# A change to a kernel

A Trainium2 kernel in raw Bass. Each change is traced through the code before it is run; then its result is given, and at the end why.

## The inputs

From the reference program:

~~~python
kernel_name = 'mk_xattn_ffn_d2_seqx_r4_d5cd06'
~~~

The reference program's inputs, by name, type and shape:

~~~text
x: float32 [2, 1024, 256]
ctx_768: float32 [2, 77, 192]
L0_xattn_Wq: float32 [256, 512]
L0_xattn_Wk: float32 [192, 512]
L0_xattn_Wv: float32 [192, 512]
L0_xattn_Wo: float32 [512, 256]
L0_xattn_bo: float32 [256]
L0_ffn_q_w: float32 [256, 256]
L0_ffn_q_b: float32 [256]
L0_ffn_k_w: float32 [256, 128]
L0_ffn_k_b: float32 [128]
L0_ffn_v_w: float32 [256, 128]
L0_ffn_v_b: float32 [128]
L0_ffn_o_w: float32 [256, 256]
L0_ffn_o_b: float32 [256]
L0_ffn_router_w: float32 [256, 8]
L0_ffn_router_b: float32 [8]
L0_ffn_w1: float32 [8, 256, 512]
L0_ffn_b1: float32 [8, 512]
L0_ffn_w2: float32 [8, 512, 256]
L0_ffn_b2: float32 [8, 256]
L1_xattn_Wq: float32 [256, 256]
L1_xattn_bq: float32 [256]
L1_xattn_Wkv: float32 [512, 192]
L1_xattn_bkv: float32 [512]
L1_xattn_Wo: float32 [256, 256]
L1_xattn_bo: float32 [256]
L1_ffn_ln1_g: float32 [256]
L1_ffn_ln1_b: float32 [256]
L1_ffn_w1: float32 [1024, 256]
L1_ffn_b1: float32 [1024]
L1_ffn_ln2_g: float32 [1024]
L1_ffn_ln2_b: float32 [1024]
L1_ffn_w2: float32 [256, 1024]
L1_ffn_b2: float32 [256]
~~~

## The kernel

This version passes the check below. Parts that the changes do not touch are left out, as marked.

~~~python
from contextlib import ExitStack
import concourse.bass as bass
import numpy as np
from concourse import mybir
F32 = mybir.dt.float32
F32R = mybir.dt.float32r
BF16 = mybir.dt.bfloat16
U32 = mybir.dt.uint32
ALU = mybir.AluOpType
ACT = mybir.ActivationFunctionType
AX = mybir.AxisListType
P = 128
BATCH, SEQ, DIM = 2, 1024, 256
TILES = BATCH * SEQ // P
PAIRS = TILES // 2
TILES_PER_BATCH = SEQ // P
KD = DIM // P
CTX, CDIM = 77, 192
# ... lines 19 to 21 left out
HJ = GH * CTX
HALF = HJ // 2
HJT = (HJ + P - 1) // P
HJR = HJ - (HJT - 1) * P
class Scope:
    def __init__(self, nc, ctx, tag):
        self.nc, self.ctx, self.tag, self.sems = nc, ctx, tag, []
        ctx.callback(self.clear)
    def sb(self, name, shape, dt=F32):
        return self.ctx.enter_context(self.nc.sbuf_tensor(f"{self.tag}_{name}", shape, dt))
    def ps(self, name, shape, dt=F32):
        return self.ctx.enter_context(self.nc.psum_tensor(f"{self.tag}_{name}", shape, dt))
    def sem(self, name):
        self.sems.append(self.nc.alloc_semaphore(f"{self.tag}_{name}"))
        return self.sems[-1]
# ... lines 37 to 39 left out
LEAD = 3
def has(t):
    return t + 1 + LEAD
def two_ago(t):
    return t - 1 + LEAD
def one_ago(t):
# ... lines 46 to 51 stand in the diff
    head = (lag + 1) // 2
    for i in range(2 * head):
# ... lines 54 to 67 left out
def phase_xattn0(nc, X, stats, prefetch, set_up, ident, x_loaded, x, ctxT, WqT, Wk, Wv, Wo, bo, mask2, identd):
    with ExitStack() as ctx:
        m = Scope(nc, ctx, "xa0")
        R = 4
# ... lines 72 to 76 left out
        wo = m.sb("wo", [P, R, DIM])
        bo_sb = m.sb("bo", [P, DIM])
        mask = m.sb("mask", [P, 2])
        kblk = m.sb("kblk", [P, BATCH, R, pair])
        vblk = m.sb("vblk", [P, BATCH, R, HJ])
        G = m.sb("G", [P, BATCH, KD, HJ])
        U = m.sb("U", [P, BATCH, HJT, DIM])
# ... lines 84 to 93 left out
        ps_x = m.ps("ps_x", [P, 512])
        ps_s = m.ps("ps_s", [P, 2, 2, 512])
        ps_p = m.ps("ps_p", [P, 2, 512])
        ps_o = m.ps("ps_o", [P, 512])
        kv_in, w_in, bo_in, zeroed = m.sem("kv_in"), m.sem("w_in"), m.sem("bo_in"), m.sem("zeroed")
        prep_pe, prep_dve, prep_act = m.sem("prep_pe"), m.sem("prep_dve"), m.sem("prep_act")
# ... lines 100 to 102 left out
        exped, summed, inverted, weighted = m.sem("exped"), m.sem("summed"), m.sem("inverted"), m.sem("weighted")
        pturned, pT_in, projected = m.sem("pturned"), m.sem("pT_in"), m.sem("projected")
        biased, added, s_next = m.sem("biased"), m.sem("added"), m.sem("s_next")
        KV_LOADS, LOADS, BO_LOADS = 7, 3, 2
# ... lines 107 to 112 stand in the diff
            for k, (at, rows) in enumerate(((0, P), (P, C2))):
                sp.dma_start(ctx_sb[0:rows, k, :], ctxT[at:at + rows, :]).then_inc(kv_in, 16)
                sp.dma_start(wk[0:rows, k, :], Wk[at:at + rows, :]).then_inc(kv_in, 16)
                sp.dma_start(wv[0:rows, k, :], Wv[at:at + rows, :]).then_inc(kv_in, 16)
# ... lines 117 to 125 left out
        def _(pe):
# ... lines 127 to 135 left out
            for b in range(BATCH):
                for k in range(KD):
                    n = b * KD + k
                    pe.wait_ge(prep_dve, 1)
                    pe.wait_ge(prep_dve, 2)
                    if n >= 2:
                        pe.wait_ge(prep_act, n - 1)
                    for r in range(R):
                        mm = pe.matmul(ps_s[:, n % 2, r // 2, (r % 2) * pair:(r % 2 + 1) * pair],
# ... lines 145 to 165 stand in the diff
                    pe.wait_ge(shifted, two_ago(t))
                    for half in range(2):
# ... lines 168 to 172 left out
                if live(i):
                    t = i
                    pe.wait_ge(normed, has(t))
                    pe.wait_ge(xT_in, one_ago(t))
# ... lines 177 to 182 stand in the diff
                    pe.wait_ge(pT_in, one_ago(t))
                    for j in range(HJT):
                        rows = U_rows(j)
                        mm = pe.transpose(ps_p[0:rows, j // 4, (j % 4) * P:(j % 4 + 1) * P],
                                          pr[:, s, j * P:j * P + rows], ident[:, :])
                    mm.then_inc(pturned, 1)
                if live(i - 4):
# ... lines 190 to 192 left out
                    for j in range(HJT):
                        rows = U_rows(j)
# ... lines 195 to 263 left out
        def _(pool):
# ... lines 265 to 268 left out
            def turn(i, par):
# ... lines 270 to 273 left out
                if live(i - 2):
# ... lines 275 to 277 left out
                    pool.tensor_tensor(v, v, rc[:, s, :].unsqueeze(2).to_broadcast([P, GH, CTX]),
                                       ALU.mult).then_inc(weighted, 1)
            turns(pool, LAG, turn)
        @block.scalar
        def _(act):
            for n in range(BATCH * KD):
# ... lines 284 to 294 stand in the diff
                act.sem_inc(s, LEAD)
            def turn(i, par):
                if live(i):
                    t = i
                    act.wait_ge(turned, has(t))
# ... lines 300 to 305 stand in the diff
                    act.wait_ge(projected, two_ago(t))
                    act.activation(pT[:, s, 0:4, :].rearrange("p k n -> p (k n)"), ps_p[:, 0, :], ACT.Copy)
                    act.activation(pT[0:HJR, s, 4, :], ps_p[0:HJR, 1, 0:P], ACT.Copy).then_inc(pT_in, 1)
# ... lines 309 to 313 left out
HEADS, HD = 16, 8
GROUP = 4
GROUPS = BATCH * HEADS // GROUP
GROWS = GROUP * HD
PARTS = 3
# ... lines 319 to 321 left out
CHUNK = 512
CHUNKS = BATCH * SEQ // CHUNK
# ... lines 324 to 334 left out
        for n, (dst, value) in enumerate(((self.q[64:MAXROW, :, :, :].bitcast(F32), 0.0),
                                          (self.k[64:MAXROW, :, :, :].bitcast(F32), 0.0),
                                          (self.k[MAXROW:MAXROW + PARTS, :, :, :].bitcast(F32), two_minus_ones),
                                          (self.v[:, :, :, :, :], 0.0), (self.v[:, :, :, :, HD:HD + 1], 1.0))):
# ... lines 339 to 342 left out
        rows = bass.ds(g * GROWS, GROWS)
# ... lines 344 to 354 left out
        self.w_in = m.sem("w_in")
        self.loads = 7
    def load(self, sp, Wq, Wk, Wv, qb, kb, vb):
        for n, src in enumerate((Wq, Wk, Wv)):
# ... lines 359 to 363 left out
def phase_qkv(nc, X, stats, W, ident, identb, B, qkd):
    with ExitStack() as ctx:
        m = Scope(nc, ctx, "qkv")
        V = B.V
        w, qb_sb, kb_sb, vb_sb, w_in = W.w, W.qb, W.kb, W.vb, W.w_in
# ... lines 369 to 372 left out
        full = m.sb("full", [P, 2, 2, CHUNK])
        part = m.sb("part", [P, 2, 2, PARTS, CHUNK], BF16)
        ps_x = m.ps("ps_x", [P, KD, CHUNK])
# ... lines 376 to 381 left out
        residual, stored = m.sem("residual"), [m.sem(f"stored{n}") for n in range(2)]
        LOADS = W.loads
        STORES = 2
        scale = float(HD) ** -0.5
# ... lines 386 to 529 left out
        ps_o = m.ps("ps_o", [P, 2, 512])
# ... lines 531 to 728 left out
EXPERTS, FF = 8, 512
FT = FF // P
CT = CHUNK // P
def f32(ap):
    return ap.bitcast(F32)
# ... lines 734 to 750 stand in the diff
    with ExitStack() as ctx:
        m = Scope(nc, ctx, "moe")
        mla_hi, mla_lo = m.sb("mla_hi", [P, KD, BATCH * SEQ], F32R), m.sb("mla_lo", [P, KD, BATCH * SEQ], F32R)
        acc = m.sb("acc", [P, TILES, DIM])
        ow_sb, ob_sb, rw_sb, rb_sb, iota_sb, b2_sb, w_in = R.ow, R.ob, R.rw, R.rb, R.iota, R.b2, R.w_in
        logit = m.sb("logit", [P, TILES, EXPERTS])
# ... lines 757 to 759 left out
        big = m.sb("big", [P, TILES])
        pair = m.sb("pair", [P, TILES, 2])
        first = m.sb("first", [P, TILES, EXPERTS])
# ... lines 763 to 766 left out
        b1_sb = m.sb("b1", [P, 2, FT])
        one = m.sb("one", [P, KD])
        g = m.sb("g", [P, 2, FT, CHUNK])
# ... lines 770 to 780 stand in the diff
        w_ready, hid_made, hid_out, lo_made, out_made, out_added = (m.sem("w_ready"), m.sem("hid_made"), m.sem("hid_out"),
                                                                    m.sem("lo_made"), m.sem("out_made"), m.sem("out_added"))
        b2_added, scaled, counted, set_up = m.sem("b2_added"), m.sem("scaled"), m.sem("counted"), m.sem("set_up")
        LOADS = R.loads
        CHAIN = 13 + 2 * TILES
        SPLITS = 5
        W_LEAD, HID_LEAD, OUT_LEAD, ADD_LEAD = 2 * SPLITS, 2 * FT, CHUNKS * CT + 1, CT
        EPAIRS = EXPERTS // 2
# ... lines 789 to 794 left out
        def _(sp):
            def sums(c):
                s, b, at = c % 2, c // 2, (c % 2) * CHUNK
# ... lines 798 to 818 left out
        def _(pool):
# ... lines 820 to 826 stand in the diff
                    e = i * 2 + s
                    pool.wait_ge(raw_in[s], 48 * (i + 1))
                    pool.wait_ge(out_made, OUT_LEAD + (e - 1) * CHUNKS * CT)
# ... lines 830 to 839 left out
        def _(pe):
            pe.sem_inc(out_made, OUT_LEAD)
            def project(c):
# ... lines 843 to 848 left out
                mm.then_inc(mla_made, 1)
            def route(c):
                s = c % 2
# ... lines 852 to 861 stand in the diff
            for c in range(CHUNKS):
# ... lines 863 to 868 stand in the diff
                    at = slice(c * CHUNK, (c + 1) * CHUNK)
                    for i, (w, x) in enumerate(((w1_hi, mla_hi), (w1_lo, mla_hi), (w1_hi, mla_lo))):
                        for k in range(KD):
                            mm = pe.matmul(ps_h[f][:, :], w[:, s, k, f * P:(f + 1) * P], x[:, k, at],
                                           start=i == 0 and k == 0, stop=i == 2 and k == KD - 1)
                    mm.then_inc(hid_made, 1)
            def output(n, s, sg):
                pe.wait_ge(lo_made, (n + 1) * FT)
                for t in range(CT):
                    pe.wait_ge(out_added, n * CT + t + 1)
                    for i, (x, w) in enumerate(((g_hi, w2_hi), (g_lo, w2_hi), (g_hi, w2_lo))):
                        for f in range(FT):
                            mm = pe.matmul(ps_o[t][:, 0:DIM], x[:, sg, f, t * P:(t + 1) * P], w[:, s, f, :],
# ... lines 882 to 890 stand in the diff
                    if more or j + 1 < 2 * CHUNKS:
                        if (j + 1) % CHUNKS == 0:
                            pe.wait_ge(w_ready, W_LEAD + (e0 + (j + 1) // CHUNKS + 1) * SPLITS)
                        hidden(n + 1, (j + 1) // CHUNKS % 2, (j + 1) % CHUNKS, (j + 1) % 2)
                    output(n, j // CHUNKS, j % 2)
            expert_pairs(pe, run)
        @block.scalar
# ... lines 898 to 912 stand in the diff
            act.wait_ge(routed, CHUNKS)
            with act.Fori(0, EPAIRS) as i:
                for j in range(2 * CHUNKS):
# ... lines 916 to 922 left out
        def _(dve):
# ... lines 924 to 931 left out
            dve.wait_ge(w_in, 16 * LOADS)
            divide(1)
            for c in range(CHUNKS):
# ... lines 935 to 959 stand in the diff
            linked(dve.reciprocal(big[:, :], big[:, :]))
            linked(dve.tensor_tensor(logit[:, :, :], logit[:, :, :], big[:, :].unsqueeze(2).to_broadcast(wide), ALU.mult))
            for t in range(TILES):
                dve.max(top[:, t, :], logit[:, t, :]).then_inc(chain, 1)
# ... lines 964 to 975 left out
            for n, dst in ((0, first), (1, combine)):
                dve.tensor_tensor(dst[:, :, :], iota_sb[:, :].unsqueeze(1).to_broadcast(wide),
                                  indexf[:, :, n].unsqueeze(2).to_broadcast(wide), ALU.is_equal).then_inc(placed, 1)
                dve.wait_ge(placed, n + 1)
                linked(dve.tensor_tensor(dst[:, :, :], dst[:, :, :], pair[:, :, n].unsqueeze(2).to_broadcast(wide),
# ... lines 981 to 987 stand in the diff
                    dve.tensor_tensor(g_lo[:, sg, f, :], g[:, sg, f, :], f32(g_hi[:, sg, f, :]), ALU.subtract).then_inc(lo_made, 1)
            def add(n, e, c, last):
                weight = [combine[:, c * CT + t, bass.ds(e, 1)] for t in range(CT)]
# ... lines 991 to 1019 left out
GROUPS1 = 2
# ... lines 1021 to 1023 left out
        self.wq, self.wk, self.wv, self.wo = (m.sb(n, [P, 2, DIM]) for n in ("wq", "wk", "wv", "wo"))
# ... lines 1025 to 1027 left out
        self.w_in = m.sem("w_in")
        self.loads = 14
    def load(self, sp, ctxT, Wq, Wk, Wv, Wo, bq, bk, bv, bo, mask8):
        for k, (at, rows) in enumerate(((0, P), (P, C2))):
            for dst, src in ((self.ctx, ctxT), (self.wk, Wk), (self.wv, Wv)):
                sp.dma_start(dst[0:rows, k, :], src[at:at + rows, :]).then_inc(self.w_in, 16)
        for dst, src in ((self.bq, bq), (self.bk, bk), (self.bv, bv), (self.mask, mask8)):
            sp.dma_start(dst[:, :], src).then_inc(self.w_in, 16)
        for dst, src in ((self.wq, Wq), (self.wo, Wo)):
# ... lines 1037 to 1039 left out
def phase_xattn1(nc, X, stats, W, prefetch, ident):
    with ExitStack() as ctx:
        m = Scope(nc, ctx, "xa1")
        ctx_sb, wq, wk, wv, wo, mask, w_in = W.ctx, W.wq, W.wk, W.wv, W.wo, W.mask, W.w_in
        bq_sb, bk_sb, bv_sb, bo_sb = W.bq, W.bk, W.bv, W.bo
        kblk = m.sb("kblk", [P, BATCH, GROUPS1, HJ])
        vT = m.sb("vT", [P, BATCH, GROUPS1, HJ])
        vblk = m.sb("vblk", [P, BATCH, GROUPS1, HJT, P])
# ... lines 1048 to 1056 left out
        ps_x = m.ps("ps_x", [P, 512])
        ps_s = m.ps("ps_s", [P, GROUPS1, 2, 512])
        ps_p = m.ps("ps_p", [P, 2, 512])
        ps_o = m.ps("ps_o", [P, 512])
        prep_pe, prep_dve, prep_act = m.sem("prep_pe"), m.sem("prep_dve"), m.sem("prep_act")
# ... lines 1062 to 1065 left out
        scored, maxed, shifted, exped, summed, inverted, weighted, pturned, pT_in = (
            [m.sem(f"{n}{g}") for g in range(GROUPS1)] for n in pairs)
        s_next = m.sem("s_next")
        attended, aT_in, projected, biased, added = (m.sem("attended"), m.sem("aT_in"), m.sem("projected"),
                                                     m.sem("biased"), m.sem("added"))
        LOADS = W.loads
        LAG = 5
        def rows_of(i):
            return P if i < HJT - 1 else HJR
# ... lines 1075 to 1079 left out
        def _(pe):
            pe.wait_ge(w_in, 16 * LOADS)
            for n, w in enumerate((wk, wv)):
                for g in range(GROUPS1):
                    for k, rows in enumerate((P, C2)):
# ... lines 1085 to 1103 stand in the diff
                pe.wait_ge(weighted[g], has(t))
                pe.wait_ge(pT_in[1 - g], one_ago(t) if g == 0 else has(t))
                for j in range(HJT):
                    rows = rows_of(j)
# ... lines 1108 to 1110 left out
            def turn(i, par):
# ... lines 1112 to 1138 left out
                if live(i):
                    t = i
                    pe.wait_ge(xT_in, has(t))
                    for g in range(GROUPS1):
                        for k in range(KD):
# ... lines 1144 to 1149 stand in the diff
                    pe.wait_ge(added, one_ago(t))
                    for g in range(GROUPS1):
                        for j in range(HJT):
                            rows = rows_of(j)
# ... lines 1154 to 1156 left out
            turns(pe, LAG, turn)
        @block.vector
# ... lines 1159 to 1165 stand in the diff
                        dve.scalar_tensor_tensor(
                            out=dst[:, b, g, :].rearrange("p (h j) -> p h j", h=GH),
# ... lines 1168 to 1173 stand in the diff
                if live(i):
                    t = i
                    dve.wait_ge(turned, two_ago(t))
# ... lines 1177 to 1182 stand in the diff
                        dve.wait_ge(exped[g], has(t))
                        dve.wait_ge(weighted[g], two_ago(t))
                        dve.tensor_reduce(sm[:, s, g, :], pr[:, s, g, :].rearrange("p (h j) -> p h j", j=CTX), AX.X,
                                          ALU.add).then_inc(summed[g], 1)
                        dve.wait_ge(summed[g], has(t))
                        dve.reciprocal(rc[:, s, g, :], sm[:, s, g, :]).then_inc(inverted[g], 1)
                for g in range(GROUPS1):
                    if live(i - 1):
                        t, s = i - 1, 1 - par
                        dve.wait_ge(scored[g], has(t))
                        src = ps_s[:, g, :, 0:HALF].rearrange("p a (h j) -> p a h j", j=CTX)
# ... lines 1194 to 1213 left out
        def _(pool):
# ... lines 1215 to 1217 left out
            def turn(i, par):
# ... lines 1219 to 1225 left out
                if live(i - 1):
# ... lines 1227 to 1229 left out
                    pool.tensor_tensor(X[:, x, :], X[:, x, :], bo_sb[:, :], ALU.add).then_inc(biased, 1)
            turns(pool, LAG, turn)
        @block.scalar
# ... lines 1233 to 1245 stand in the diff
                act.wait_ge(pturned[g], has(t))
                act.wait_ge(attended, two_ago(t))
                act.activation(pT[:, s, g, 0:4, :].rearrange("p k n -> p (k n)"), ps_p[:, 0, :], ACT.Copy)
                act.activation(pT[0:HJR, s, g, 4, :], ps_p[0:HJR, 1, 0:P], ACT.Copy).then_inc(pT_in[g], 1)
# ... lines 1250 to 1252 left out
            def turn(i, par):
# ... lines 1254 to 1272 left out
                if live(i):
                    t = i
                    act.wait_ge(queried, has(t))
# ... lines 1276 to 1281 stand in the diff
POOL_B1 = 512
POOL_LN = 768
ROUND = 12582912.0
# ... lines 1285 to 1288 left out
        self.b2, self.g1, self.n1 = m.sb("b2", [P, DIM]), m.sb("g1", [P, DIM]), m.sb("n1", [P, DIM])
        self.w_in, self.v_in = m.sem("w_in"), m.sem("v_in")
        self.vloads = 12
    def load(self, sp, w1T, w2T, b1, b2, g1, n1, g2, n2):
        for n, (src, k) in enumerate(((w1T, KD), (w2T, KH))):
            sp.dma_start(self.raw[:, n, :].rearrange("p (k n) -> p k n", k=k),
                         src.rearrange("(k p) n -> p k n", p=P)).then_inc(self.w_in, 16)
        for dst, src in ((self.g1, g1), (self.n1, n1), (self.b1, b1), (self.g2, g2), (self.n2, n2), (self.b2, b2)):
            for n in range(2):
                sp.dma_start(dst[64 * n:64 * (n + 1), :], src.partition_broadcast(64)).then_inc(self.v_in, 16)
def phase_ffn(nc, X, stats, W, ident, identb, out):
    with ExitStack() as ctx:
        m = Scope(nc, ctx, "ffn")
        raw, w_in, v_in = W.raw, W.w_in, W.v_in
        b1_sb, g2_sb, n2_sb, b2_sb, g1_sb, n1_sb = W.b1, W.g2, W.n2, W.b2, W.g1, W.n1
# ... lines 1304 to 1307 left out
        wsum, wmean, winv, wfac = m.sb("wsum", [P, 2]), m.sb("wmean", [P, 2]), m.sb("winv", [P, 2]), m.sb("wfac", [P, 2])
# ... lines 1309 to 1319 left out
        amax, ainv, fac = m.sb("amax", [P, TILES]), m.sb("ainv", [P, TILES]), m.sb("fac", [P, TILES])
        ps_t = m.ps("ps_t", [P, 2, 1024], BF16)
        ps_y = m.ps("ps_y", [P, 2, HID])
# ... lines 1323 to 1328 left out
        first = {n: m.sem(f"first_{n}") for n in names + ("gelued", "y_full", "y_rest")}
        second = {n: m.sem(f"second_{n}") for n in names}
        biased, stored, rest_ln = m.sem("biased"), m.sem("stored"), m.sem("rest_ln")
# ... lines 1332 to 1352 left out
                        pool.wait_ge(sems["centred"], has(t))
                        pool.tensor_tensor(zs, zs, gain[:, 0:width], ALU.mult).then_inc(sems["gained"], 1)
                        pool.wait_ge(sems["gained"], has(t))
                        pool.wait_ge(sems["rounded"], two_ago(t))
                        pool.tensor_tensor(h[:, par, 0:width], zs, shift[:, 0:width], ALU.add).then_inc(sems["quant"], 1)
# ... lines 1358 to 1377 left out
                        pe.wait_ge(sems["rounded"], has(t))
# ... lines 1379 to 1385 left out
                        pe.wait_ge(sems["used"], two_ago(t))
# ... lines 1387 to 1391 left out
                        mm.then_inc(sems["made"], 1)
# ... lines 1393 to 1397 left out
        def _(dve):
# ... lines 1399 to 1416 left out
            for sems in (first, second):
                dve.sem_inc(sems["scaled"], LEAD)
# ... lines 1419 to 1460 stand in the diff
                dve.bn_aggr(mv2[:, t, :], stats2[:, t, :]).then_inc(s_stats2, 1)
            dve.wait_ge(s_stats2, 3 * TILES)
            dve.tensor_scalar(root2[:, :], mv2[:, :, 1], EPS, None, ALU.add).then_inc(s_var2, 1)
            dve.wait_ge(s_root2, 1)
            dve.reciprocal(rstd2[:, :], root2[:, :]).then_inc(s_rstd2, 1)
# ... lines 1466 to 1480 stand in the diff
            act.wait_ge(w_in, 32)
# ... lines 1482 to 1485 left out
            for sems in (first, second):
                for n in ("centred", "rounded", "qT_in"):
                    act.sem_inc(sems[n], LEAD)
            for n in ("used", "gelued"):
# ... lines 1490 to 1505 stand in the diff
                        act.wait_ge(sems["made"], two_ago(t))
                        act.activation(qT[:, s, 0:width], ps_t[:, s, 0:width], ACT.Copy).then_inc(sems["qT_in"], 1)
                    if gelu and live(i - 4):
                        t, s = i - 4, par
                        act.wait_ge(sems["made"], has(t))
                        act.wait_ge(sems["gelued"], two_ago(t))
                        act.activation(y[:, s, :], ps_y[:, s, :], ACT.Identity, scale=fac[:, bass.ds(t, 1)]).then_inc(sems["used"], 1)
# ... lines 1513 to 1515 left out
                        act.wait_ge(sems["y_rest"], has(t))
                        act.activation(G[:, t, :], y[:, s, :], ACT.Gelu).then_inc(sems["gelued"], 1)
# ... lines 1518 to 1524 left out
def program(nc, a, out):
    with ExitStack() as ctx:
        X = ctx.enter_context(nc.sbuf_tensor("X", [P, TILES, DIM], F32))
        stats = ctx.enter_context(nc.sbuf_tensor("stats", [P, TILES, 6], F32))
        ident = ctx.enter_context(nc.sbuf_tensor("ident", [P, P], F32))
# ... lines 1530 to 1534 left out
        with ExitStack() as last:
            R, C = RouterWeights(Scope(nc, last, "rw")), CrossWeights(Scope(nc, last, "xaw"))
            with ExitStack() as attn:
                W, B = QkvWeights(Scope(nc, attn, "qkvw")), AttentionBuffers(Scope(nc, attn, "attn"))
# ... lines 1539 to 1554 left out
def layout(inputs):
# ... lines 1556 to 1561 left out
    a = {
# ... lines 1563 to 1566 left out
        "ident": np.eye(P, dtype=np.float32),
        "Wq": by_dimension(g["L0_ffn_q_w"].reshape(DIM, HEADS, 2 * HD)[:, :, :HD]),
        "qb": by_dimension(g["L0_ffn_q_b"].reshape(1, HEADS, 2 * HD)[:, :, :HD]).T,
# ... lines 1570 to 1576 stand in the diff
        "Wk1": kv1[:, 0].reshape(DIM, CDIM).T, "Wv1": kv1[:, 1].reshape(DIM, CDIM).T,
        "bq1": g["L1_xattn_bq"].reshape(GROUPS1, P).T, "bo1": g["L1_xattn_bo"],
        "bk1": bkv1[:, 0].reshape(GROUPS1, P).T, "bv1": bkv1[:, 1].reshape(GROUPS1, P).T,
# ... lines 1580 to 1596 left out
~~~

## The check

Each version is built for the chip and then run in the instruction-level simulator with its race detector on. The run must end, and the outputs must be finite and agree with the reference within bounds. A version can fail by a data race, a semaphore race, a deadlock, NaN or inf, wrong values, a read of memory that it has not written, or a refusal by the build. The simulator fills memory that was never written with NaN and refuses most reads of bytes that still belong to an earlier tile. The race detector takes semaphore waits and drains, with what follows from them, as order. Queue order serves between TensorE's matmuls and transposes, except in the row-tile case below; on another engine it does not order a compute instruction's write after an earlier compute instruction's read, whatever the distance. It also counts as data races, when nothing orders them, two engines on one PSUM bank and 32-partition quadrant, reads included; two matmuls from different row tiles of one tiling mode into one bank and quadrant; and two Pool instructions in which different Q7 cores both read or both write the same 16 partitions, the cores being counted from each operand's start partition. A wait on an engine's compute instruction covers its earlier compute instructions. Most reads of SBUF or PSUM bytes last written under another tensor's name are refused, padding included.

## Change 1, to the kernel above

~~~diff
--- before.py
+++ after.py
@@ -46,6 +46,8 @@
     return t + LEAD
 def live(t):
     return not isinstance(t, int) or 0 <= t < TILES
+def is_turn(i, n):
+    return isinstance(i, int) and i == n
 def tile_of(t, parity):
     return parity * TILES_PER_BATCH + t // 2
 def turns(eng, lag, turn):
@@ -107,6 +109,10 @@
         LAG = 4
         def U_rows(i):
             return P if i < HJT - 1 else HJR
+        def U_bank(n):
+            return ps_o if n % 2 else ps_p[:, 0, :]
+        def U_of_turn(i):
+            return range(*((2 * HJT * k + 2) // 3 for k in (i, i + 1))) if isinstance(i, int) and i < 3 else ()
         block = ctx.enter_context(nc.Block())
         @block.sync
         def _(sp):
@@ -145,21 +151,23 @@
                                        wqT[:, r, k * P:(k + 1) * P], kblk[:, b, r, :],
                                        start=True, stop=True)
                     mm.then_inc(prep_pe, 1)
-            for b in range(BATCH):
-                for i in range(HJT):
-                    n = b * HJT + i
+            def make_U(which):
+                for n in which:
+                    b, i = n // HJT, n % HJT
                     if n >= 2:
                         pe.wait_ge(prep_act, 3 + n)
                     rows = U_rows(i)
                     over = [r for r in range(R) if r * pair < i * P + rows and (r + 1) * pair > i * P]
                     for r in over:
-                        mm = pe.matmul((ps_o, ps_x)[n % 2][0:rows, 0:DIM], vblk[:, b, r, i * P:i * P + rows], wo[:, r, :],
+                        mm = pe.matmul(U_bank(n)[0:rows, 0:DIM], vblk[:, b, r, i * P:i * P + rows], wo[:, r, :],
                                        start=r == over[0], stop=r == over[-1])
                     mm.then_inc(prep_pe, 1)
             for s in (turned, scored, pturned, projected):
                 pe.sem_inc(s, LEAD)
-            pe.wait_ge(prep_act, 4 + 2 * HJT)
+            pe.wait_ge(prep_act, 4)
             def turn(i, par):
+                if is_turn(i, 3):
+                    pe.wait_ge(prep_act, 4 + 2 * HJT)
                 if live(i - 1):
                     t, s = i - 1, 1 - par
                     pe.wait_ge(xT_in, has(t))
@@ -177,6 +185,7 @@
                     for k in range(KD):
                         mm = pe.transpose(ps_x[:, k * P:(k + 1) * P], xn[:, par, k * P:(k + 1) * P], ident[:, :])
                     mm.then_inc(turned, 1)
+                make_U(U_of_turn(i))
                 if live(i - 3):
                     t, s = i - 3, 1 - par
                     pe.wait_ge(weighted, has(t))
@@ -284,11 +293,6 @@
                 act.wait_ge(prep_pe, 3 + n)
                 act.activation(G[:, n // KD, n % KD, :].rearrange("p (a c) -> p a c", a=2),
                                ps_s[:, n % 2, :, 0:HALF], ACT.Copy).then_inc(prep_act, 1)
-            for n in range(BATCH * HJT):
-                act.wait_ge(prep_pe, 3 + BATCH * KD + n)
-                rows = U_rows(n % HJT)
-                act.activation(U[0:rows, n // HJT, n % HJT, :], (ps_o, ps_x)[n % 2][0:rows, 0:DIM],
-                               ACT.Copy).then_inc(prep_act, 1)
             act.wait_ge(s_var, 1)
             act.activation(root[:, :], root[:, :], ACT.Sqrt).then_inc(s_root, 1)
             for s in (xT_in, exped, pT_in):
@@ -300,6 +304,11 @@
                     act.wait_ge(scored, two_ago(t))
                     act.activation(xT[:, par, :, :].rearrange("p k n -> p (k n)"), ps_x[:, 0:DIM],
                                    ACT.Copy).then_inc(xT_in, 1)
+                for n in U_of_turn(i):
+                    act.wait_ge(prep_pe, 3 + BATCH * KD + n)
+                    rows = U_rows(n % HJT)
+                    act.activation(U[0:rows, n // HJT, n % HJT, :], U_bank(n)[0:rows, 0:DIM],
+                                   ACT.Copy).then_inc(prep_act, 1)
                 if live(i - 3):
                     t, s = i - 3, 1 - par
                     act.wait_ge(pturned, has(t))
@@ -734,17 +743,15 @@
 class RouterWeights:
     def __init__(self, m):
         self.ow, self.ob = m.sb("ow", [P, DIM]), m.sb("ob", [P, KD])
-        self.rw, self.rb = m.sb("rw", [P, KD, EXPERTS]), m.sb("rb", [P, EXPERTS])
+        self.rw, self.rb = m.sb("rw", [P, KD, EXPERTS]), m.sb("rb", [EXPERTS, 1])
         self.iota = m.sb("iota", [P, EXPERTS])
         self.b2 = m.sb("b2", [P, EXPERTS * DIM])
         self.w_in = m.sem("w_in")
-        self.loads = 10
+        self.loads = 7
     def load(self, sp, ow, ob, rw, rb, b2, iota):
-        for dst, src in ((self.ow, ow), (self.ob, ob), (self.iota, iota)):
+        for dst, src in ((self.ow, ow), (self.ob, ob), (self.rb, rb), (self.iota, iota)):
             sp.dma_start(dst[:, :], src).then_inc(self.w_in, 16)
         sp.dma_start(self.rw[:, :, :], rw.rearrange("(k p) e -> p k e", p=P)).then_inc(self.w_in, 16)
-        for n in range(4):
-            sp.dma_start(self.rb[32 * n:32 * (n + 1), :], rb.partition_broadcast(32)).then_inc(self.w_in, 16)
         for n in range(2):
             sp.dma_start(self.b2[64 * n:64 * (n + 1), :], b2.partition_broadcast(64)).then_inc(self.w_in, 16)
 def phase_moe(nc, X, stats, R, prefetch, ident, aon, aod, w1, b1, w2):
@@ -770,11 +777,12 @@
         g_hi, g_lo = m.sb("g_hi", [P, 2, FT, CHUNK], F32R), m.sb("g_lo", [P, 2, FT, CHUNK], F32R)
         full = g[:, 0, :, :].rearrange("p (s k) n -> p s k n", k=KD)
         num, den = g[:, 1, 0:2, :], g[:, 1, 2:4, :]
+        logitT = acc[0:EXPERTS, 0:TILES // 2, :].rearrange("p t n -> p (t n)").rearrange("p (c n) -> p c n", c=CHUNKS)
         ps_h = [m.ps(f"ps_h{n}", [P, CHUNK]) for n in range(FT)]
         ps_o = [m.ps(f"ps_o{n}", [P, 512]) for n in range(CT)]
         sums_in = [m.sem(f"sums_in{n}") for n in range(2)]
-        inverted, divided, mla_made, mla_full, hi_made, mla_split = (
-            m.sem("inverted"), m.sem("divided"), m.sem("mla_made"), m.sem("mla_full"), m.sem("hi_made"), m.sem("mla_split"))
+        inverted, divided, mla_made, mla_full, mla_split = (
+            m.sem("inverted"), m.sem("divided"), m.sem("mla_made"), m.sem("mla_full"), m.sem("mla_split"))
         routed, logits, chain, placed, exped = (m.sem("routed"), m.sem("logits"), m.sem("chain"), m.sem("placed"),
                                                 m.sem("exped"))
         raw_in = [m.sem(f"raw_in{n}") for n in range(2)]
@@ -820,7 +828,7 @@
             pool.sem_inc(w_ready, W_LEAD)
             pool.memset(one[:, :], 1.0).then_inc(set_up, 1)
             pool.wait_ge(set_up, 1)
-            pool.memset(acc[:, :, :], 0.0).then_inc(set_up, 1)
+            pool.memset(acc[:, TILES // 2:, :], 0.0).then_inc(set_up, 1)
             pool.wait_ge(set_up, 2)
             with pool.Fori(0, EPAIRS) as i:
                 for s in range(2):
@@ -852,10 +860,8 @@
                 pe.wait_ge(mla_full, c + 1)
                 if c >= 2:
                     pe.wait_ge(logits, c - 1)
-                for t in range(CT):
-                    for k in range(KD):
-                        mm = pe.matmul(ps_o[s][:, t * EXPERTS:(t + 1) * EXPERTS], full[:, s, k, t * P:(t + 1) * P],
-                                       rw_sb[:, k, :], start=k == 0, stop=k == KD - 1)
+                for k in range(KD):
+                    mm = pe.matmul(ps_o[s][0:EXPERTS, :], rw_sb[:, k, :], full[:, s, k, :], start=k == 0, stop=k == KD - 1)
                 mm.then_inc(routed, 1)
             pe.wait_ge(w_in, 16 * LOADS)
             project(0)
@@ -863,6 +869,11 @@
                 if c + 1 < CHUNKS:
                     project(c + 1)
                 route(c)
+            pe.wait_ge(logits, CHUNKS)
+            for t in range(TILES):
+                mm = pe.transpose(ps_o[2][:, t * EXPERTS:(t + 1) * EXPERTS], logitT[:, t // CT, t % CT * P:(t % CT + 1) * P],
+                                  ident[0:EXPERTS, 0:EXPERTS])
+            mm.then_inc(routed, 1)
             def hidden(n, s, c, sg):
                 for f in range(FT):
                     pe.wait_ge(hid_out, n * 2 * FT + 2 * (f + 1))
@@ -882,9 +893,11 @@
                                            start=i == 0 and f == 0, stop=i == 2 and f == FT - 1)
                     mm.then_inc(out_made, 1)
             pe.wait_ge(w_ready, W_LEAD + SPLITS)
+            pe.wait_ge(mla_full, CHUNKS)
+            pe.wait_ge(mla_split, 1)
+            hidden(0, 0, 0, 0)
             pe.wait_ge(mla_split, CHUNKS)
-            hidden(0, 0, 0, 0)
-            pe.wait_ge(logits, CHUNKS)
+            pe.wait_ge(chain, 2)
             def run(e0, more):
                 for j in range(2 * CHUNKS):
                     n = e0 * CHUNKS + j
@@ -898,15 +911,22 @@
         def _(act):
             act.sem_inc(hid_out, HID_LEAD)
             act.wait_ge(w_in, 16 * LOADS)
-            for c in range(CHUNKS):
+            def mla_out(c):
                 s = c % 2
                 act.wait_ge(mla_made, c + 1)
                 if c >= 2:
                     act.wait_ge(mla_split, c - 1)
                     act.wait_ge(routed, c - 1)
                 for k in range(KD):
-                    ins = act.activation(full[:, s, k, :], ps_h[s * KD + k][:, :], ACT.Identity, bias=ob_sb[:, k:k + 1])
+                    for dst in (full[:, s, k, :], mla_hi[:, k, c * CHUNK:(c + 1) * CHUNK]):
+                        ins = act.activation(dst, ps_h[s * KD + k][:, :], ACT.Identity, bias=ob_sb[:, k:k + 1])
                 ins.then_inc(mla_full, 1)
+            mla_out(0)
+            for c in range(CHUNKS):
+                if c + 1 < CHUNKS:
+                    mla_out(c + 1)
+                act.wait_ge(routed, c + 1)
+                act.activation(logitT[:, c, :], ps_o[c % 2][0:EXPERTS, :], ACT.Identity, bias=rb_sb[:, :]).then_inc(logits, 1)
             act.wait_ge(chain, 2)
             act.activation(logit[:, :, :], logit[:, :, :], ACT.Exp).then_inc(exped, 1)
             act.wait_ge(mla_split, CHUNKS)
@@ -935,25 +955,20 @@
                 s = c % 2
                 at = c * CHUNK
                 dve.wait_ge(mla_full, c + 1)
-                dve.tensor_copy(mla_hi[:, :, at:at + CHUNK], full[:, s, :, :]).then_inc(hi_made, 1)
-                dve.wait_ge(hi_made, c + 1)
                 dve.tensor_tensor(mla_lo[:, :, at:at + CHUNK], full[:, s, :, :], f32(mla_hi[:, :, at:at + CHUNK]),
                                   ALU.subtract).then_inc(mla_split, 1)
                 if c + 2 < CHUNKS:
                     divide(c + 2)
-                dve.wait_ge(routed, c + 1)
-                dve.tensor_tensor(logit[:, c * CT:(c + 1) * CT, :],
-                                  ps_o[s][:, 0:CT * EXPERTS].rearrange("p (t e) -> p t e", e=EXPERTS),
-                                  rb_sb[:, :].unsqueeze(1).to_broadcast([P, CT, EXPERTS]), ALU.add).then_inc(logits, 1)
             made = [0]
             def linked(ins):
                 made[0] += 1
                 ins.then_inc(chain, 1)
                 dve.wait_ge(chain, made[0])
             wide = [P, TILES, EXPERTS]
-            dve.wait_ge(logits, CHUNKS)
-            linked(dve.tensor_reduce(big[:, :], logit[:, :, :], AX.X, ALU.max))
-            linked(dve.tensor_tensor(logit[:, :, :], logit[:, :, :], big[:, :].unsqueeze(2).to_broadcast(wide),
+            dve.wait_ge(routed, CHUNKS + 1)
+            made_logits = ps_o[2][:, 0:TILES * EXPERTS].rearrange("p (t e) -> p t e", e=EXPERTS)
+            linked(dve.tensor_reduce(big[:, :], made_logits, AX.X, ALU.max))
+            linked(dve.tensor_tensor(logit[:, :, :], made_logits, big[:, :].unsqueeze(2).to_broadcast(wide),
                                      ALU.subtract))
             dve.wait_ge(exped, 1)
             linked(dve.tensor_reduce(big[:, :], logit[:, :, :], AX.X, ALU.add))
@@ -981,7 +996,8 @@
                                          ALU.mult))
             linked(dve.tensor_tensor(combine[:, :, :], combine[:, :, :], first[:, :, :], ALU.add))
             assert made[0] == CHAIN, made[0]
-            dve.wait_ge(set_up, 2)
+            dve.memset(acc[:, 0:TILES // 2, :], 0.0).then_inc(set_up, 1)
+            dve.wait_ge(set_up, 3)
             def low(n, sg):
                 for f in range(FT):
                     dve.wait_ge(hid_out, HID_LEAD + n * 2 * FT + 2 * (f + 1))
@@ -1085,19 +1101,19 @@
                         mm = pe.matmul(ps_s[:, n, g, 0:BATCH * CTX], w[0:rows, k, g * P:(g + 1) * P],
                                        ctx_sb[0:rows, k, :], start=k == 0, stop=k == 1)
                     mm.then_inc(prep_pe, 1)
-            pe.wait_ge(prep_dve, 2 * BATCH * GROUPS1)
-            n = 0
-            for b in range(BATCH):
-                for g in range(GROUPS1):
-                    if n:
-                        pe.wait_ge(prep_act, n)
-                    for i in range(HJT):
-                        rows = rows_of(i)
-                        mm = pe.transpose(ps_p[0:rows, i // 4, (i % 4) * P:(i % 4 + 1) * P],
-                                          vT[:, b, g, i * P:i * P + rows], ident[:, :])
-                    mm.then_inc(prep_pe, 1)
-                    n += 1
-            pe.wait_ge(prep_act, n)
+            def v_blocks():
+                pe.wait_ge(prep_dve, 2 * BATCH * GROUPS1)
+                n = 0
+                for b in range(BATCH):
+                    for g in range(GROUPS1):
+                        if n:
+                            pe.wait_ge(prep_act, n)
+                        for i in range(HJT):
+                            rows = rows_of(i)
+                            mm = pe.transpose(ps_p[0:rows, i // 4, (i % 4) * P:(i % 4 + 1) * P],
+                                              vT[:, b, g, i * P:i * P + rows], ident[:, :])
+                        mm.then_inc(prep_pe, 1)
+                        n += 1
             for s in (turned, queried, *scored, *pturned, attended, projected):
                 pe.sem_inc(s, LEAD)
             def turn_p(t, s, g):
@@ -1144,6 +1160,10 @@
                             mm = pe.matmul(ps_x[:, g * P:(g + 1) * P], wq[:, k, g * P:(g + 1) * P], xT[:, par, k, :],
                                            start=k == 0, stop=k == KD - 1)
                     mm.then_inc(queried, 1)
+                if is_turn(i, 0):
+                    v_blocks()
+                if is_turn(i, 3):
+                    pe.wait_ge(prep_act, BATCH * GROUPS1)
                 if live(i - 4):
                     t, s = i - 4, par
                     pe.wait_ge(pT_in[1], has(t))
@@ -1159,7 +1179,7 @@
         def _(dve):
             norm_stats(dve, s_root, stats, mv, root, rstd, s_stats, s_var, s_rstd, 0)
             dve.wait_ge(w_in, 16 * LOADS)
-            for n, (dst, bias) in enumerate(((kblk, bk_sb), (vT, bv_sb))):
+            def blocks(n, dst, bias):
                 dve.wait_ge(prep_pe, 2 * (n + 1))
                 for b in range(BATCH):
                     for g in range(GROUPS1):
@@ -1168,6 +1188,7 @@
                             in0=ps_s[:, n, g, b * CTX:(b + 1) * CTX].unsqueeze(1).to_broadcast([P, GH, CTX]),
                             scalar=bias[:, g:g + 1], in1=mask[:, :].unsqueeze(2).to_broadcast([P, GH, CTX]),
                             op0=ALU.add, op1=ALU.mult).then_inc(prep_dve, 1)
+            blocks(0, kblk, bk_sb)
             for s in (normed, *maxed, *shifted, *summed, *inverted, added):
                 dve.sem_inc(s, LEAD)
             def turn(i, par):
@@ -1177,6 +1198,8 @@
                     x = tile_of(t, par)
                     dve.tensor_scalar(xn[:, par, :], X[:, x, :], mv[:, x, 0:1], rstd[:, bass.ds(x, 1)],
                                       ALU.subtract, ALU.mult).then_inc(normed, 1)
+                if is_turn(i, 0):
+                    blocks(1, vT, bv_sb)
                 if live(i - 2):
                     t, s = i - 2, par
                     for g in range(GROUPS1):
@@ -1233,13 +1256,14 @@
         def _(act):
             act.wait_ge(s_var, 1)
             act.activation(root[:, :], root[:, :], ACT.Sqrt).then_inc(s_root, 1)
-            n = 0
-            for b in range(BATCH):
-                for g in range(GROUPS1):
-                    act.wait_ge(prep_pe, 5 + n)
-                    act.activation(vblk[:, b, g, 0:4, :].rearrange("p k n -> p (k n)"), ps_p[:, 0, :], ACT.Copy)
-                    act.activation(vblk[0:HJR, b, g, 4, :], ps_p[0:HJR, 1, 0:P], ACT.Copy).then_inc(prep_act, 1)
-                    n += 1
+            def v_blocks():
+                n = 0
+                for b in range(BATCH):
+                    for g in range(GROUPS1):
+                        act.wait_ge(prep_pe, 5 + n)
+                        act.activation(vblk[:, b, g, 0:4, :].rearrange("p k n -> p (k n)"), ps_p[:, 0, :], ACT.Copy)
+                        act.activation(vblk[0:HJR, b, g, 4, :], ps_p[0:HJR, 1, 0:P], ACT.Copy).then_inc(prep_act, 1)
+                        n += 1
             for s in (xT_in, qT_in, *exped, *pT_in, aT_in):
                 act.sem_inc(s, LEAD)
             def copy_p(t, s, g):
@@ -1276,6 +1300,8 @@
                     act.wait_ge(scored[1], two_ago(t))
                     act.activation(qT[:, par, 0, :], ps_x[:, 0:P], ACT.Identity, bias=bq_sb[:, 0:1])
                     act.activation(qT[:, par, 1, :], ps_x[:, P:2 * P], ACT.Identity, bias=bq_sb[:, 1:2]).then_inc(qT_in, 1)
+                if is_turn(i, 0):
+                    v_blocks()
             turns(act, LAG, turn)
 HID = 1024
 KH = HID // P
@@ -1419,42 +1445,46 @@
             for s in (second["used"], first["y_rest"], rest_ln):
                 dve.sem_inc(s, LEAD)
             dve.wait_ge(v_in, 16 * VLOADS)
-            def quantise(sems, t, s, width, wn):
-                col = bass.ds(t, 1)
+            def quantise(sems, t, s, width, wn, others):
+                go = live(t)
+                col = bass.ds(t, 1) if go else None
                 hs = h[:, s, 0:width]
-                if width > POOL_LN:
-                    zs = z[:, s, POOL_LN:width]
-                    dve.wait_ge(sems["centred"], has(t))
-                    dve.tensor_tensor(zs, zs, g2_sb[:, POOL_LN:width], ALU.mult).then_inc(rest_ln, 1)
-                    dve.wait_ge(rest_ln, LEAD + 2 * t + 1)
-                    dve.wait_ge(sems["rounded"], two_ago(t))
-                    dve.tensor_tensor(h[:, s, POOL_LN:width], zs, n2_sb[:, POOL_LN:width], ALU.add).then_inc(rest_ln, 1)
-                    dve.wait_ge(rest_ln, LEAD + 2 * t + 2)
-                dve.wait_ge(sems["quant"], has(t))
-                dve.tensor_reduce(amax[:, col], hs, AX.X, ALU.max, apply_absolute_value=True).then_inc(sems["scaled"], 1)
-                dve.wait_ge(sems["scaled"], LEAD + 6 * t + 1)
-                dve.tensor_scalar(amax[:, col], amax[:, col], 1e-5, None, ALU.max).then_inc(sems["scaled"], 1)
-                dve.wait_ge(sems["scaled"], LEAD + 6 * t + 2)
-                dve.reciprocal(ainv[:, col], amax[:, col]).then_inc(sems["scaled"], 1)
-                dve.tensor_scalar(fac[:, col], amax[:, col], wfac[:, wn:wn + 1], None, ALU.mult).then_inc(sems["scaled"], 1)
-                dve.wait_ge(sems["scaled"], LEAD + 6 * t + 4)
-                dve.tensor_scalar(hs, hs, ainv[:, col], 127.0, ALU.mult, ALU.mult).then_inc(sems["scaled"], 1)
-                dve.wait_ge(sems["scaled"], LEAD + 6 * t + 5)
-                dve.tensor_scalar(hs, hs, 127.0, ROUND, ALU.min, ALU.add).then_inc(sems["scaled"], 1)
+                if go:
+                    dve.wait_ge(sems["quant"], has(t))
+                    dve.tensor_reduce(amax[:, col], hs, AX.X, ALU.max, apply_absolute_value=True).then_inc(sems["scaled"], 1)
+                others[0]()
+                if go:
+                    dve.wait_ge(sems["scaled"], LEAD + 6 * t + 1)
+                    dve.tensor_scalar(amax[:, col], amax[:, col], 1e-5, None, ALU.max).then_inc(sems["scaled"], 1)
+                others[1]()
+                if go:
+                    dve.wait_ge(sems["scaled"], LEAD + 6 * t + 2)
+                    dve.reciprocal(ainv[:, col], amax[:, col]).then_inc(sems["scaled"], 1)
+                    dve.tensor_scalar(fac[:, col], amax[:, col], wfac[:, wn:wn + 1], None, ALU.mult).then_inc(sems["scaled"], 1)
+                others[2]()
+                if go:
+                    dve.wait_ge(sems["scaled"], LEAD + 6 * t + 4)
+                    dve.tensor_scalar(hs, hs, ainv[:, col], 127.0, ALU.mult, ALU.mult).then_inc(sems["scaled"], 1)
+                others[3]()
+                if go:
+                    dve.wait_ge(sems["scaled"], LEAD + 6 * t + 5)
+                    dve.tensor_scalar(hs, hs, 127.0, ROUND, ALU.min, ALU.add).then_inc(sems["scaled"], 1)
             def turn1(i, par):
-                if live(i - 1):
-                    t = i - 1
-                    quantise(first, t, 1 - par, DIM, 0)
-                    dve.tensor_tensor(X[:, t, :], X[:, t, :], b2_sb[:, :], ALU.add).then_inc(biased, 1)
-                if live(i - 6):
-                    t = i - 6
-                    dve.wait_ge(first["gelued"], has(t))
-                    for n in range(2):
+                def residual():
+                    if live(i - 1):
+                        t = i - 1
+                        dve.tensor_tensor(X[:, t, :], X[:, t, :], b2_sb[:, :], ALU.add).then_inc(biased, 1)
+                def statistics(n):
+                    if live(i - 6):
+                        t = i - 6
+                        dve.wait_ge(first["gelued"], has(t))
                         dve.bn_stats(stats2[:, t, 6 * n:6 * n + 6], G[:, t, n * 512:(n + 1) * 512]).then_inc(s_stats2, 1)
-                if live(i - 4):
-                    t, ys = i - 4, y[:, par, POOL_B1:HID]
-                    dve.wait_ge(first["used"], has(t))
-                    dve.tensor_tensor(ys, ys, b1_sb[:, POOL_B1:HID], ALU.add).then_inc(first["y_rest"], 1)
+                def bias():
+                    if live(i - 4):
+                        t, ys = i - 4, y[:, par, POOL_B1:HID]
+                        dve.wait_ge(first["used"], has(t))
+                        dve.tensor_tensor(ys, ys, b1_sb[:, POOL_B1:HID], ALU.add).then_inc(first["y_rest"], 1)
+                quantise(first, i - 1, 1 - par, DIM, 0, (residual, lambda: statistics(0), lambda: statistics(1), bias))
             turns(dve, 6, turn1)
             dve.wait_ge(s_stats2, 2 * TILES)
             for t in range(TILES):
@@ -1466,15 +1496,27 @@
             dve.wait_ge(s_rstd2, 1)
             less_mean(nmr2, mv2, rstd2)
             round_weight(1)
+            dve.wait_ge(biased, TILES)
             def turn2(i, par):
+                zs = z[:, par, POOL_LN:HID]
+                def gain():
+                    if live(i):
+                        dve.wait_ge(second["centred"], has(i))
+                        dve.tensor_tensor(zs, zs, g2_sb[:, POOL_LN:HID], ALU.mult).then_inc(rest_ln, 1)
+                def shift():
+                    if live(i):
+                        dve.wait_ge(rest_ln, LEAD + 2 * i + 1)
+                        dve.wait_ge(second["rounded"], two_ago(i))
+                        dve.tensor_tensor(h[:, par, POOL_LN:HID], zs, n2_sb[:, POOL_LN:HID], ALU.add).then_inc(rest_ln, 1)
+                def result():
+                    if live(i - 5):
+                        t, s = i - 5, 1 - par
+                        dve.wait_ge(second["made"], has(t))
+                        dve.scalar_tensor_tensor(out=X[:, t, :], in0=ps_y[:, s, 0:DIM], scalar=fac[:, bass.ds(t, 1)],
+                                                 in1=X[:, t, :], op0=ALU.mult, op1=ALU.add).then_inc(second["used"], 1)
                 if live(i - 1):
-                    quantise(second, i - 1, 1 - par, HID, 1)
-                if live(i - 5):
-                    t, s = i - 5, 1 - par
-                    dve.wait_ge(second["made"], has(t))
-                    dve.wait_ge(biased, TILES)
-                    dve.scalar_tensor_tensor(out=X[:, t, :], in0=ps_y[:, s, 0:DIM], scalar=fac[:, bass.ds(t, 1)],
-                                             in1=X[:, t, :], op0=ALU.mult, op1=ALU.add).then_inc(second["used"], 1)
+                    dve.wait_ge(rest_ln, LEAD + 2 * (i - 1) + 2)
+                quantise(second, i - 1, 1 - par, HID, 1, (gain, result, shift, lambda: None))
             turns(dve, 5, turn2)
         @block.scalar
         def _(act):
@@ -1490,16 +1532,18 @@
                 act.sem_inc(first[n], LEAD)
             def layer(sems, width, x, rst, neg, gelu):
                 def turn(i, par):
+                    if live(i):
+                        t, s = i, par
+                        act.wait_ge(sems["quant"], two_ago(t))
+                        if width > POOL_LN:
+                            act.wait_ge(rest_ln, LEAD + 2 * (t - 2) + 2)
+                        act.activation(z[:, s, 0:width], x[:, t, :], ACT.Identity, bias=neg[:, bass.ds(t, 1)],
+                                       scale=rst[:, bass.ds(t, 1)]).then_inc(sems["centred"], 1)
                     if live(i - 2):
                         t, s = i - 2, par
                         act.wait_ge(sems["scaled"], LEAD + 6 * t + 6)
                         act.wait_ge(sems["turned"], two_ago(t))
                         act.activation(q[:, s, 0:width], h[:, s, 0:width], ACT.Copy, bias=-ROUND).then_inc(sems["rounded"], 1)
-                    if live(i):
-                        t, s = i, par
-                        act.wait_ge(sems["quant"], two_ago(t))
-                        act.activation(z[:, s, 0:width], x[:, t, :], ACT.Identity, bias=neg[:, bass.ds(t, 1)],
-                                       scale=rst[:, bass.ds(t, 1)]).then_inc(sems["centred"], 1)
                     if live(i - 3):
                         t, s = i - 3, 1 - par
                         act.wait_ge(sems["turned"], has(t))
@@ -1570,7 +1614,7 @@
         "Wk": by_dimension(g["L0_ffn_k_w"]), "kb": by_dimension(g["L0_ffn_k_b"]).T,
         "Wv": g["L0_ffn_v_w"], "vb": g["L0_ffn_v_b"],
         "ow": g["L0_ffn_o_w"][:P], "ob": g["L0_ffn_o_b"].reshape(KD, P).T,
-        "rw": g["L0_ffn_router_w"], "rb": g["L0_ffn_router_b"], "b2": g["L0_ffn_b2"].reshape(-1),
+        "rw": g["L0_ffn_router_w"], "rb": g["L0_ffn_router_b"].reshape(EXPERTS, 1), "b2": g["L0_ffn_b2"].reshape(-1),
         "iota": np.tile(np.arange(EXPERTS, dtype=np.float32), (P, 1)),
         "w1": g["L0_ffn_w1"], "w2": g["L0_ffn_w2"], "b1": g["L0_ffn_b1"].reshape(EXPERTS, FT, P).transpose(0, 2, 1),
         "Wq1": g["L1_xattn_Wq"].T, "Wo1": g["L1_xattn_Wo"].T,
~~~

### Trace

1. Hunks in order.
 - Helper `is_turn`.
 - xa0 helpers `U_bank` and `U_of_turn`. The ten U products move into turns 0 to 2 on PE and ScalarE, banks ps_o/ps_x become ps_p bank 0/ps_o, semaphores prep_pe/prep_act.
 - RouterWeights: rb becomes [EXPERTS, 1], loads 10 to 7.
 - moe: logits are made transposed (8 partitions, 512 columns) in ps_o[0/1], copied by ScalarE into `logitT` (a view of acc), and transposed back into ps_o[2].
 - moe: ScalarE writes mla_hi; hi_made goes.
 - moe: acc zeroing is split between Pool and DVE on `set_up`.
 - moe: PE starts `hidden(0, 0, 0, 0)` earlier.
 - xa1: the v blocks move into turn 0 on PE, DVE and ScalarE.
 - ffn: `quantise` is interleaved with other DVE work; `rest_ln` waits move; ScalarE centres first.
 - layout: rb reshaped.

2. xa0 ranges. HJT is 5 (the fifth block goes to bank `j // 4` = 1). `(10k + 2) // 3` for k = 0..3 gives 0, 4, 7, 10, so turns 0, 1, 2 take n = 0-3, 4-6, 7-9: all ten. LAG 4 gives head 2, so turns 0 to 3 are plain ints and `is_turn(i, 3)` fires.

3. xa0 semaphores. Four G copies bring prep_act to 4; U block n brings it to 5+n. PE at n waits for 3+n, which means block n-2 is out of the same bank. ScalarE waits prep_pe 7+n, matching two prior, four G and n+1 U. Does turn 0 lock? PE issues `turned` before `make_U`; ScalarE copies xT, then the U blocks, so no. First pipeline use of ps_p is at turn 3, behind `pe.wait_ge(prep_act, 4 + 2 * HJT)` = 14; ps_o is written and U is read at turn 4. G and ps_s are covered by prep_act 4.

4. moe loads: ow, ob, rb, iota (4), rw (1), b2 (2) = 7, equal to `self.loads`. rb as an [8, 1] bias matches the 8 output partitions.

5. moe routing shapes. `acc[0:8, 0:8, :]` has 8*256 = 2048 columns, viewed as 4 chunks of 512. The matmul takes rw [128, 8] stationary and full [128, 512] moving, one whole bank out, which the Trainium skill's PSUM page permits. `route(2)` waits logits 1, so ps_o[0] was evacuated by ScalarE. The transposes put 16*8 = 128 columns into ps_o[2], with ident[0:8, 0:8].

6. Does the ScalarE order lock? mla_out(0), then mla_out(1), routed 1, logitT 0; then mla_out(2) waits mla_made 3, mla_split 1, routed 1. PE issues project(2) before route(1), and route(2) needs only logits 1. Last trip: routed 4 needs logits 2, already given. No cycle. The full slot waits mla_split c-1 and routed c-1, covering both readers. mla_lo reads mla_hi after mla_full, whose increment is on the last of the four activations.

7. DVE waits routed 5 and reads ps_o[2], one PSUM input per instruction. PE waits chain 2 before output into ps_o, so both DVE reads are done. The early hidden waits mla_full 4 (all ps_h read) and mla_split 1 (chunk 0 of mla_lo). The chain count keeps its two links, so CHAIN is unchanged.

8. acc zeroing, memory. Pool writes `acc[:, TILES // 2:, :]`, disjoint from logitT. DVE overwrites tiles 0-7 after routed 5, which follows the PE transposes, which follow logits 4. Data is ordered.

9. acc zeroing, semaphore. Pool:
 `pool.memset(one[:, :], 1.0).then_inc(set_up, 1)`, `pool.wait_ge(set_up, 1)`, the acc memset with +1, `pool.wait_ge(set_up, 2)`.
 DVE now adds `dve.memset(acc[:, 0:TILES // 2, :], 0.0).then_inc(set_up, 1)`.
 Can Pool's wait for 2 be met by something other than its own second memset? After `one` the value is 1; a DVE increment makes it 2 while Pool's acc memset is still running. What would keep DVE later? DVE's memset follows the chain, which follows mla_full, routed, chain, placed and exped. Those come from the sums loads, PE projections, and ScalarE. PE's first w_ready wait stands after the transposes that increment routed, so Pool's loop is not upstream. The only printed DVE wait for Pool's second increment is the following `dve.wait_ge(set_up, 3)`; the old wait for 2 at this place was replaced and now stands after the increment.

10. Could a hidden line supply the order? Lines 924 to 931 and 964 to 975 are left out; a wait on set_up at 1 there would not reach the second memset. A wait for 2 by DVE would order DVE behind that memset, and even that would need to count as order against Pool's own wait, a second waiter. In time the chain runs many microseconds after Pool's memset, so values come right; but the check works on order, not on time. The wait for 2 has two possible pairs of increments: {one, Pool acc} or {one, DVE acc}. That is a semaphore race by the stated rule. The wait for 3 itself needs all three and is sound.

11. xa1. LAG 5 gives turns 0 to 5 as ints. PE turn 0 issues queried, then v_blocks waits prep_dve 8; DVE makes normed 0 and then blocks(1). ScalarE does xT and qT before its v_blocks, so nothing cycles. ps_s is free for scoring at turn 1 because prep_dve 8 was waited. The is_turn(3) wait may stand after a hidden turn_p call; turn_p waits weighted, which descends from exped, and ScalarE issues exped after its v_blocks, so ps_p is free anyway.

12. ffn, second layer. rest_ln reaches LEAD+2i+1 at gain(i), LEAD+2i+2 at shift(i). For t=0 ScalarE waits LEAD-2 = 1; for t=2 LEAD+2 = shift(0) done; for t=15 LEAD+28 = shift(13). DVE waits LEAD+2(i-1)+2 before reducing h of tile i-1. gain(i) needs centred(i), which ScalarE now issues before rounded(i-2); shift(i) needs rounded(i-2), whose scaled count 6(i-2)+6 came from DVE turn i-1. No cycle. Only DVE increments rest_ln.

13. ffn, first layer. residual runs after the quant wait for tile i-1, hence after centred read X. statistics(n) waits gelued(i-6), which needs y_rest from DVE turn i-2; bias comes last. scaled counts 6 per tile as before. biased is waited to TILES before turn2.

14. Weighing. The only fault found is in step 9: `set_up` now takes increments from two engines, and Pool's wait for 2 is not ordered with DVE's. The detector should meet it on any schedule; nothing earlier in the xa0 changes fails. The doubt lies in unseen DVE lines that might wait for set_up 2. The forecast is a semaphore race.

Verdict before the run: it fails with a semaphore race (chance of passing: 17 in 100).

### Result

The version failed with a semaphore race.

~~~text
SemaphoreRace: DVE (I-9313) increments semaphore 126:moe_set_up from 2 to 3 and is not ordered after Pool (I-7327)'s wait for it >= 1, which can be met by Pool (I-7325) (incremented it to 1) and also by this update: on hardware the wait may pass after either.
~~~

## Trying a fix

Step 9 found the fault: I-9313 is DVE's acc memset, raising `set_up` from 2 to 3. The message names Pool's earlier wait, for 1 (I-7327), met by the `one` memset I-7325. A DVE wait for 2 before the increment orders it after everything both Pool waits count.

~~~diff
--- before.py
+++ after.py
@@ -997,4 +997,5 @@
             linked(dve.tensor_tensor(combine[:, :, :], combine[:, :, :], first[:, :, :], ALU.add))
             assert made[0] == CHAIN, made[0]
+            dve.wait_ge(set_up, 2)
             dve.memset(acc[:, 0:TILES // 2, :], 0.0).then_inc(set_up, 1)
             dve.wait_ge(set_up, 3)
~~~

Both Pool increments now precede DVE's, so neither Pool wait can be met early by it. Pool issues both memsets ahead of its expert loop and needs nothing from DVE for them, so the new wait adds no cycle; the total stays 3 and no memory moves. The remaining risk is a fault further on, in the reordered xa1 or ffn work, that the first message hid; steps 11 to 13 found none, though several lines are left out. Chance of passing: 79 in 100.

The patched version passed the check.

The pass confirms that one DVE wait for 2 settles the order for both of Pool's waits; the patched version was not run on a chip. It cures the fault and keeps the split of the zeroing. It gives up only the chance for DVE's memset to run beside Pool's `acc` memset, which `dve.wait_ge(set_up, 3)` awaited anyway. The printed lines show no second place to mend, and the xa0, xa1 and ffn hunks were not tested alone.

## Why change 1 failed

The deciding rule belongs to waits for at least a count: an increment that a wait did not count is safe when it is ordered after the wait, or after the increments that the wait counted. Before the change the printed lines had only Pool incrementing `set_up`, and DVE merely waited for 2 at this place.

Harm on a chip is unclear and not run. Passing the wait for 1 early would only let the `acc` memset start beside the memset of `one`, which are different tensors. An early pass of the wait for 2 would reach a Pool loop whose body is partly left out.

The trace in hindsight. The forecast was right, and step 9 decided it. It worked through "The wait for 2"; the message names Pool's wait for 1, which steps 9 and 14 did not name as a victim. The mechanism is the same, and the wait for 2 is exposed by the same increment.

Step 6 is false in "`route(2)` needs only logits 1": it also has `pe.wait_ge(mla_full, c + 1)`, here 3. `mla_out(2)` gives that before ScalarE waits for routed 2, so still no cycle follows.

Step 10 doubted whether a DVE wait for 2 would count against Pool's own wait. It does: it puts DVE's increment after those that Pool's waits count, and the patched version passed with it. The failure also settles that no unseen DVE wait gave this order. The pass, in the simulator, leaves the other changes without a fault found.

To carry over. When part of a job moves to another engine and its increment joins an existing semaphore, list every wait on that semaphore, the first engine's own low waits included, and check that the new increment is ordered after each one it could meet and that does not count it, or after the increments which that wait counts.
